# First full version of the fused kernel: layer norm, mLSTM cross-attention with the context, residual, second layer norm and ternary/int8 Hadamard FFN, on five hand-synchronised engine streams

A Trainium2 kernel in raw Bass, reviewed for correctness before it was run.

## The reference

~~~python
import numpy as np
import jax
import jax.numpy as jnp
def _softmax(x, axis=-1):
    return jax.nn.softmax(x, axis=axis)
def _gelu(x):
    return jax.nn.gelu(x, approximate=True)
def _silu(x):
    return jax.nn.silu(x)
def _sigmoid(x):
    return jax.nn.sigmoid(x)
def _layernorm(x, axis=-1, eps=1e-05):
    m = jnp.mean(x, axis=axis, keepdims=True)
    v = jnp.var(x, axis=axis, keepdims=True)
    return (x - m) / jnp.sqrt(v + eps)
def _scatter_add(tgt, idx, src, axis=0):
    return tgt.at[idx].add(src)
def _segment_sum(src, seg, n):
    return jax.ops.segment_sum(src, seg, n)
kernel_name = 'mk_xattn_ffn_d1_seqx_r8_069daa'
def setup_inputs(seed: int=0):
    np.random.seed(seed)
    _w = jnp.asarray
    def _rec_inputs():
        import jax
        import jax.numpy as jnp
        _rk = jax.random.key(seed)
        x = -0.0002928 + 1 * jax.random.normal(jax.random.fold_in(_rk, 1), (8, 128, 256), jnp.float32)
        _lenS = 128 - jax.random.randint(jax.random.fold_in(_rk, 7), (8,), 0, max(1, 128 // 4) + 1, jnp.int32)
        _lenS2 = 128 - jax.random.randint(jax.random.fold_in(_rk, 8), (8,), 0, max(1, 128 // 4) + 1, jnp.int32)
        _ctx_2048P = jax.random.normal(jax.random.fold_in(_rk, 11), (8, 16, 256), jnp.float32)
        _ctx_2048c = jax.random.dirichlet(jax.random.fold_in(_rk, 511), 0.3 * jnp.ones((16,), jnp.float32), (8, 128))
        _ctx_2048t = jnp.einsum('bsk,bkd->bsd', _ctx_2048c, _ctx_2048P)
        _ctx_2048t = _ctx_2048t * jax.lax.rsqrt(jnp.mean(jnp.square(_ctx_2048t)) + 1e-12) * 0.953939
        ctx_2048 = -1.39393e-06 + 0.999914 * (_ctx_2048t + 0.3 * jax.random.normal(jax.random.fold_in(_rk, 611), (8, 128, 256), jnp.float32))
        return (x, ctx_2048)
    x, ctx_2048 = _rec_inputs()
    def _L0_xattn_setup():
        import jax, jax.numpy as jnp
        import numpy as np
        B, S, E, NH = (2, 128, 256, 16)
        DH = E // NH
        EPS = 1e-06
        def _mlstm_forward(q, k, v, Wi, bi, Wf, bf, ln_scale):
            b, s, e = q.shape
            nh = Wi.shape[1]
            dh = e // nh
            x = jnp.concatenate([q, k, v], axis=-1)
            ig = (x @ Wi + bi).transpose(0, 2, 1)[..., None]
            fg = (x @ Wf + bf).transpose(0, 2, 1)[..., None]
            split = lambda t: t.reshape(b, s, nh, dh).transpose(0, 2, 1, 3)
            qh, kh, vh = (split(q), split(k), split(v))
            log_f = jax.nn.log_sigmoid(fg)
            log_f_cum = jnp.concatenate([jnp.zeros((b, nh, 1, 1), q.dtype), jnp.cumsum(log_f, axis=2)], axis=2)
            fg_mat = log_f_cum - jnp.transpose(log_f_cum, (0, 1, 3, 2))
            ltr = jnp.tril(jnp.ones((s, s), dtype=bool))
            log_fg = jnp.where(ltr, fg_mat[:, :, 1:, 1:], -jnp.inf)
            log_D = log_fg + jnp.transpose(ig, (0, 1, 3, 2))
            max_log_D = jnp.max(log_D, axis=-1, keepdims=True)
            D = jnp.exp(log_D - max_log_D)
            qk = jnp.einsum('bhsd,bhtd->bhst', qh, kh) / jnp.sqrt(jnp.asarray(dh, q.dtype))
            C = qk * D
            normalizer = jnp.maximum(jnp.abs(C.sum(-1, keepdims=True)), jnp.exp(-max_log_D))
            Cn = C / (normalizer + EPS)
            h = jnp.einsum('bhst,bhtd->bhsd', Cn, vh)
            mu = h.mean(-1, keepdims=True)
            var = ((h - mu) ** 2).mean(-1, keepdims=True)
            hn = (h - mu) * jax.lax.rsqrt(var + EPS)
            hn = hn * ln_scale.reshape(1, nh, 1, dh)
            return hn.transpose(0, 2, 1, 3).reshape(b, s, e)
        key = jax.random.key(seed)
        ks = jax.random.split(key, 6)
        q = jax.random.normal(ks[0], (B, S, E), dtype=jnp.float32)
        k = jax.random.normal(ks[1], (B, S, E), dtype=jnp.float32)
        v = jax.random.normal(ks[2], (B, S, E), dtype=jnp.float32)
        Wi = jax.random.normal(ks[3], (3 * E, NH), dtype=jnp.float32) * 0.02
        bi = jax.random.normal(ks[4], (NH,), dtype=jnp.float32) * 0.1
        Wf = jax.random.normal(ks[5], (3 * E, NH), dtype=jnp.float32) * 0.02
        bf = jnp.linspace(3.0, 6.0, NH, dtype=jnp.float32)
        ln_scale = jnp.ones((E,), dtype=jnp.float32)
        return {'q': q, 'k': k, 'v': v, 'Wi': Wi, 'bi': bi, 'Wf': Wf, 'bf': bf, 'ln_scale': ln_scale}
    _L0_xattn_all = _L0_xattn_setup()
    _L0_xattn_in = {k: v for k, v in _L0_xattn_all.items() if k in ('Wi', 'bi', 'Wf', 'bf', 'ln_scale')}
    del _L0_xattn_all
    def _L0_ffn_setup():
        import jax, jax.numpy as jnp
        import numpy as np
        ACT_BITS = 8
        EPS = 1e-05
        def act_quant(x, bits=ACT_BITS):
            qb = float(2 ** (bits - 1))
            scale = qb / jnp.clip(jnp.max(jnp.abs(x), axis=-1, keepdims=True), EPS)
            xq = jnp.clip(jnp.round(x * scale), -qb, qb - 1) / scale
            return x + jax.lax.stop_gradient(xq - x)
        def weight_quant(w):
            scale = 1.0 / jnp.clip(jnp.mean(jnp.abs(w)), EPS)
            wq = jnp.clip(jnp.round(w * scale), -1.0, 1.0) / scale
            return w + jax.lax.stop_gradient(wq - w)
        def fwht(x):
            shape = x.shape
            n = shape[-1]
            x = x.reshape(-1, n)
            h = 1
            while h < n:
                x = x.reshape(-1, n // (2 * h), 2, h)
                a, b = (x[..., 0, :], x[..., 1, :])
                x = jnp.stack([a + b, a - b], axis=-2).reshape(-1, n)
                h *= 2
            return (x * (1.0 / np.sqrt(n)).astype(np.float32)).reshape(shape)
        def bitlinear(x, w):
            return jnp.einsum('bsh,oh->bso', act_quant(x), weight_quant(w))
        def h_bitlinear(x, w):
            return jnp.einsum('bsh,oh->bso', act_quant(fwht(x)), weight_quant(w))
        key = jax.random.key(seed)
        k1, k2, k3, k4 = jax.random.split(key, 4)
        H, I = (256, 1024)
        B, S = (4, 256)
        std_in = 1.0 / np.sqrt(H)
        std_mid = 1.0 / np.sqrt(I)
        return {'x': jax.random.normal(k1, (B, S, H), dtype=jnp.float32), 'w_gate': jax.random.normal(k2, (I, H), dtype=jnp.float32) * std_in, 'w_up': jax.random.normal(k3, (I, H), dtype=jnp.float32) * std_in, 'w_down': jax.random.normal(k4, (H, I), dtype=jnp.float32) * std_mid}
    _L0_ffn_all = _L0_ffn_setup()
    _L0_ffn_in = {k: v for k, v in _L0_ffn_all.items() if k in ('w_gate', 'w_up', 'w_down')}
    del _L0_ffn_all
    return {'x': x, 'ctx_2048': ctx_2048, 'L0_xattn_Wi': _L0_xattn_in['Wi'], 'L0_xattn_bi': _L0_xattn_in['bi'], 'L0_xattn_Wf': _L0_xattn_in['Wf'], 'L0_xattn_bf': _L0_xattn_in['bf'], 'L0_xattn_ln_scale': _L0_xattn_in['ln_scale'], 'L0_ffn_w_gate': _L0_ffn_in['w_gate'], 'L0_ffn_w_up': _L0_ffn_in['w_up'], 'L0_ffn_w_down': _L0_ffn_in['w_down']}
def reference(x, ctx_2048, L0_xattn_Wi, L0_xattn_bi, L0_xattn_Wf, L0_xattn_bf, L0_xattn_ln_scale, L0_ffn_w_gate, L0_ffn_w_up, L0_ffn_w_down):
    import jax
    import jax.numpy as jnp
    def _L0_xattn_ref(q, k, v, Wi, bi, Wf, bf, ln_scale):
        import jax, jax.numpy as jnp
        import numpy as np
        B, S, E, NH = (2, 128, 256, 16)
        DH = E // NH
        EPS = 1e-06
        def _mlstm_forward(q, k, v, Wi, bi, Wf, bf, ln_scale):
            b, s, e = q.shape
            nh = Wi.shape[1]
            dh = e // nh
            x = jnp.concatenate([q, k, v], axis=-1)
            ig = (x @ Wi + bi).transpose(0, 2, 1)[..., None]
            fg = (x @ Wf + bf).transpose(0, 2, 1)[..., None]
            split = lambda t: t.reshape(b, s, nh, dh).transpose(0, 2, 1, 3)
            qh, kh, vh = (split(q), split(k), split(v))
            log_f = jax.nn.log_sigmoid(fg)
            log_f_cum = jnp.concatenate([jnp.zeros((b, nh, 1, 1), q.dtype), jnp.cumsum(log_f, axis=2)], axis=2)
            fg_mat = log_f_cum - jnp.transpose(log_f_cum, (0, 1, 3, 2))
            ltr = jnp.tril(jnp.ones((s, s), dtype=bool))
            log_fg = jnp.where(ltr, fg_mat[:, :, 1:, 1:], -jnp.inf)
            log_D = log_fg + jnp.transpose(ig, (0, 1, 3, 2))
            max_log_D = jnp.max(log_D, axis=-1, keepdims=True)
            D = jnp.exp(log_D - max_log_D)
            qk = jnp.einsum('bhsd,bhtd->bhst', qh, kh) / jnp.sqrt(jnp.asarray(dh, q.dtype))
            C = qk * D
            normalizer = jnp.maximum(jnp.abs(C.sum(-1, keepdims=True)), jnp.exp(-max_log_D))
            Cn = C / (normalizer + EPS)
            h = jnp.einsum('bhst,bhtd->bhsd', Cn, vh)
            mu = h.mean(-1, keepdims=True)
            var = ((h - mu) ** 2).mean(-1, keepdims=True)
            hn = (h - mu) * jax.lax.rsqrt(var + EPS)
            hn = hn * ln_scale.reshape(1, nh, 1, dh)
            return hn.transpose(0, 2, 1, 3).reshape(b, s, e)
        return _mlstm_forward(q, k, v, Wi, bi, Wf, bf, ln_scale)
    def _L0_ffn_ref(x, w_gate, w_up, w_down):
        import jax, jax.numpy as jnp
        import numpy as np
        ACT_BITS = 8
        EPS = 1e-05
        def act_quant(x, bits=ACT_BITS):
            qb = float(2 ** (bits - 1))
            scale = qb / jnp.clip(jnp.max(jnp.abs(x), axis=-1, keepdims=True), EPS)
            xq = jnp.clip(jnp.round(x * scale), -qb, qb - 1) / scale
            return x + jax.lax.stop_gradient(xq - x)
        def weight_quant(w):
            scale = 1.0 / jnp.clip(jnp.mean(jnp.abs(w)), EPS)
            wq = jnp.clip(jnp.round(w * scale), -1.0, 1.0) / scale
            return w + jax.lax.stop_gradient(wq - w)
        def fwht(x):
            shape = x.shape
            n = shape[-1]
            x = x.reshape(-1, n)
            h = 1
            while h < n:
                x = x.reshape(-1, n // (2 * h), 2, h)
                a, b = (x[..., 0, :], x[..., 1, :])
                x = jnp.stack([a + b, a - b], axis=-2).reshape(-1, n)
                h *= 2
            return (x * (1.0 / np.sqrt(n)).astype(np.float32)).reshape(shape)
        def bitlinear(x, w):
            return jnp.einsum('bsh,oh->bso', act_quant(x), weight_quant(w))
        def h_bitlinear(x, w):
            return jnp.einsum('bsh,oh->bso', act_quant(fwht(x)), weight_quant(w))
        gate = bitlinear(x, w_gate)
        up = bitlinear(x, w_up)
        intermediate = jax.nn.silu(gate) * up
        return h_bitlinear(intermediate, w_down)
    x = x + _L0_xattn_ref(_layernorm(x, axis=-1), ctx_2048, ctx_2048, L0_xattn_Wi, L0_xattn_bi, L0_xattn_Wf, L0_xattn_bf, L0_xattn_ln_scale)
    x = x + _L0_ffn_ref(_layernorm(x, axis=-1), L0_ffn_w_gate, L0_ffn_w_up, L0_ffn_w_down)
    return x
_drawn_inputs = setup_inputs
def setup_inputs(seed=0):
    import zlib
    import numpy as np
    out = dict(_drawn_inputs(seed))
    spreads = {'L0_xattn_ln_scale': (1.0, 0.2)}
    factors = {'L0_xattn_bi': 64.0, 'L0_xattn_Wf': 3.45}
    for name, (base, spread) in spreads.items():
        noise = np.random.default_rng([zlib.crc32(name.encode()), seed]).standard_normal(out[name].shape)
        drawn = base * np.exp(spread * noise) if base else spread * noise
        out[name] = jnp.asarray(drawn.astype(out[name].dtype))
    for name, factor in factors.items():
        out[name] = (out[name] * factor).astype(out[name].dtype)
    return out
~~~

## The kernel

A first version; none has passed the check yet.

The kernel computes the whole block in one launch, with tokens on partitions and the eight batches as the pipelined loop. The decay matrix comes from a K=15 bf16 matmul of three-way-split gate rows. Head normalisation is folded into centred values and one per-head factor. The FFN works on exact small integers in bf16, with two butterfly stages on the Vector engine and the rest of the 1024-point Hadamard transform on the PE. Every cross-engine dependency is a counted semaphore, and most scratch is double-buffered by batch parity.

~~~python
from contextlib import ExitStack
import numpy as np
import concourse.bass as bass
from concourse import mybir
P = 128
B, S, E, NH = 8, 128, 256, 16
DH = E // NH
I = 1024
NJ = 4
HG = NH // NJ
EC = E // P
IC = I // P
VW = DH + 1
EPS_LN, EPS_M, EPS_Q = 1e-5, 1e-6, 1e-5
QB = 128.0
MAGIC = 12582912.0
LOWEST = -3.0e38
ALU = mybir.AluOpType
ACT = mybir.ActivationFunctionType
AX = mybir.AxisListType
F32 = mybir.dt.float32
BF16 = mybir.dt.bfloat16
def after(eng, sem, count):
    if isinstance(count, int) and count <= 0:
        return
    eng.wait_ge(sem, count)
def build(nc, x_h, ctx_h, ctxt_h, wgate_h, bias_h, ln_h, wg_h, wu_h, wd_h, ident_h, had_h, ind_h, par_h, out_h):
    with ExitStack() as ctx:
        def sb(name, shape, dt=F32):
            return ctx.enter_context(nc.sbuf_tensor(name, shape, dt))
        def sem(name):
            return ctx.enter_context(nc.semaphore(name))
        bank = [ctx.enter_context(nc.psum_tensor(f"bank{i}", [P, 512], F32)) for i in range(4)]
        pair = [ctx.enter_context(nc.psum_tensor(f"pair{i}", [P, 1024], F32)) for i in range(2)]
        bank += [pair[0][:, 0:512], pair[0][:, 512:1024], pair[1][:, 0:512], pair[1][:, 512:1024]]
        x = sb("x", [P, B, E])
        v = sb("v", [P, B * NH, DH])
        ctxt = sb("ctxt", [P, EC, B, S])
        wgate = sb("wgate", [P, 3 * EC, 2 * NH])
        wkv = sb("wkv", [P, EC, 2 * NH])
        bias = sb("bias", [P, 2])
        ln = sb("ln", [P, E])
        ident = sb("ident", [P, P])
        identb = sb("identb", [P, P], BF16)
        had = sb("had", [P, 4 * P])
        ind = sb("ind", [12, HG * S])
        indb = sb("indb", [12, HG * S], BF16)
        par = sb("par", [P, 2])
        ones = sb("ones", [P, P])
        mhalf = sb("mhalf", [P, NH])
        stats = sb("stats", [P, 2, 6])
        mv = sb("mv", [P, 2, 2])
        veps = sb("veps", [P, 2])
        rstd = sb("rstd", [P, 2])
        xn = sb("xn", [P, 2, E])
        qt = sb("qt", [P, EC, B, S])
        logits = sb("logits", [2 * NH, B, S])
        ig = sb("ig", [P, S])
        fg = sb("fg", [P, S])
        fabs = sb("fabs", [P, S])
        fexp = sb("fexp", [P, S])
        fln = sb("fln", [P, S])
        fmin = sb("fmin", [P, S])
        logf = sb("logf", [P, S])
        fcum = sb("fcum", [P, S])
        gm = sb("gm", [P, 2, S])
        mrun = sb("mrun", [P, S])
        mrow = sb("mrow", [P, S])
        parts = sb("parts", [P, 3, 2, S], BF16)
        rest = sb("rest", [P, 2, 2, S])
        enm = sb("enm", [P, B, NH])
        vsum = sb("vsum", [P, B * NH])
        vaug = sb("vaug", [P, B * NH, VW])
        glhs = sb("glhs", [15, B * NJ, S], BF16)
        grhs = sb("grhs", [15, B * NJ, HG * S], BF16)
        qr = sb("qr", [P, 2, EC, S])
        kr = sb("kr", [P, 2, 2, EC, S])
        dt_ = sb("dt", [P, NJ, HG * S])
        cmat = sb("cmat", [P, NJ, HG * S])
        hsq = sb("hsq", [P, 2, NH, DH])
        small = sb("small", [P, 2, 8, NH])
        hout = sb("hout", [P, 2, NH, DH])
        hln = sb("hln", [P, 2, E])
        x1 = sb("x1", [P, B, E])
        stats2 = sb("stats2", [P, 2, 6])
        mv2 = sb("mv2", [P, 2, 2])
        veps2 = sb("veps2", [P, 2])
        rstd2 = sb("rstd2", [P, 2])
        y = sb("y", [P, 2, E])
        tiny = sb("tiny", [P, 2, 8])
        yq = sb("yq", [P, 2, E])
        xq = sb("xq", [P, B, E], BF16)
        stok = sb("stok", [P, B])
        wf = [sb(f"wf{n}", [P, 2048]) for n in range(3)]
        wneg = sb("wneg", [P, 2048], BF16)
        wq = [sb(f"wq{n}", [P, 2048], BF16) for n in range(3)]
        wsum = sb("wsum", [P, 3])
        wmean = sb("wmean", [P, 3])
        wthr = sb("wthr", [P, 2, 3])
        gsc = sb("gsc", [P, B])
        usc = sb("usc", [P, B])
        xqt = sb("xqt", [P, 2, EC, P], BF16)
        sg = sb("sg", [P, 2, I])
        inter = qt[:, 0, :, :].rearrange("p b s -> p (b s)")
        bf1 = cmat[:, 0:2, :].rearrange("p a n -> p (a n)")
        bf2 = cmat[:, 2:4, :].rearrange("p a n -> p (a n)")
        it = dt_[:, 0:2, :].rearrange("p a n -> p (a n)")
        hq = dt_[:, 2:4, :].rearrange("p a n -> p (a n)")
        hqi = sb("hqi", [P, I], BF16)
        hqt = sb("hqt", [P, I], BF16)
        ftiny = sb("ftiny", [P, 2, 6])
        outb = sb("outb", [P, 2, E])
        const_in = sem("const_in")
        wgate_in = sem("wgate_in")
        ctxt_in = sem("ctxt_in")
        x_in = sem("x_in")
        v_in = sem("v_in")
        wf_in = [sem(f"wf_in{n}") for n in range(3)]
        pool_const = sem("pool_const")
        identb_ok = sem("identb_ok")
        indb_ok = sem("indb_ok")
        wkv_ok = sem("wkv_ok")
        stats_ok = sem("stats_ok")
        mv_ok = sem("mv_ok")
        veps_ok = sem("veps_ok")
        rstd_ok = sem("rstd_ok")
        xn_ok = sem("xn_ok")
        qtp_ok = sem("qtp_ok")
        qt_ok = sem("qt_ok")
        logitp_ok = sem("logitp_ok")
        logit_ok = sem("logit_ok")
        gates_in = sem("gates_in")
        gate_step = sem("gate_step")
        fabs_ok = sem("fabs_ok")
        fexp_ok = sem("fexp_ok")
        fln_ok = sem("fln_ok")
        mrow_ok = sem("mrow_ok")
        mrowt_ok = sem("mrowt_ok")
        enm_ok = sem("enm_ok")
        parts_ok = sem("parts_ok")
        ind_in = sem("ind_in")
        glhs_in = sem("glhs_in")
        vsum_ok = sem("vsum_ok")
        vaug_ok = sem("vaug_ok")
        wabs_ok = sem("wabs_ok")
        wtot_ok = sem("wtot_ok")
        wmean_ok = sem("wmean_ok")
        wthr_ok = sem("wthr_ok")
        wneg_ok = sem("wneg_ok")
        wq_ok = sem("wq_ok")
        kq_ok = sem("kq_ok")
        expo_ok = sem("expo_ok")
        exp_ok = sem("exp_ok")
        mask_ok = sem("mask_ok")
        qk_ok = sem("qk_ok")
        c_ok = sem("c_ok")
        pv_ok = sem("pv_ok")
        hsq_ok = sem("hsq_ok")
        den_ok = sem("den_ok")
        dene_ok = sem("dene_ok")
        rden_ok = sem("rden_ok")
        hvar_ok = sem("hvar_ok")
        rden2_ok = sem("rden2_ok")
        hvr_ok = sem("hvr_ok")
        hve_ok = sem("hve_ok")
        hrs_ok = sem("hrs_ok")
        hfac_ok = sem("hfac_ok")
        hout_ok = sem("hout_ok")
        hln_ok = sem("hln_ok")
        x1_ok = sem("x1_ok")
        stats2_ok = sem("stats2_ok")
        mv2_ok = sem("mv2_ok")
        veps2_ok = sem("veps2_ok")
        rstd2_ok = sem("rstd2_ok")
        y_ok = sem("y_ok")
        ymax_ok = sem("ymax_ok")
        yclip_ok = sem("yclip_ok")
        yrec_ok = sem("yrec_ok")
        yk_ok = sem("yk_ok")
        yq_ok = sem("yq_ok")
        xq_ok = sem("xq_ok")
        tokscale_ok = sem("tokscale_ok")
        xqtp_ok = sem("xqtp_ok")
        xqt_ok = sem("xqt_ok")
        gate_ok = sem("gate_ok")
        up_ok = sem("up_ok")
        silu_ok = sem("silu_ok")
        inter_ok = sem("inter_ok")
        bf1_ok = sem("bf1_ok")
        bf2_ok = sem("bf2_ok")
        itp_ok = sem("itp_ok")
        it_ok = sem("it_ok")
        had_ok = sem("had_ok")
        hmax_ok = sem("hmax_ok")
        hclip_ok = sem("hclip_ok")
        hrec_ok = sem("hrec_ok")
        hk_ok = sem("hk_ok")
        hq_ok = sem("hq_ok")
        hqi_ok = sem("hqi_ok")
        hqtp_ok = sem("hqtp_ok")
        hqt_ok = sem("hqt_ok")
        down_ok = sem("down_ok")
        outb_ok = sem("outb_ok")
        out_done = sem("out_done")
        block = ctx.enter_context(nc.Block())
        qk_bank = bank[0:4]
        expo_bank = bank[4:6]
        pv_bank = [bk[:, 0:NH * VW].rearrange("p (h w) -> p h w", w=VW) for bk in bank[6:8]]
        gate2, up2 = bank[0:2], bank[2:4]
        had2, tr2 = pair[0], pair[1]
        @block.sync
        def _(sp):
            sp.dma_start(x[:, 0:2, :], x_h[:, 0:2, :]).then_inc(x_in, 16)
            sp.wait_ge(x_in, 16)
            sp.dma_start(x[:, 2:B, :], x_h[:, 2:B, :]).then_inc(x_in, 16)
            sp.dma_start(ctxt[:, :, :, :], ctxt_h).then_inc(ctxt_in, 16)
            sp.dma_start(v[:, :, :], ctx_h).then_inc(v_in, 16)
            sp.wait_ge(indb_ok, 1)
            sp.dma_start(grhs[0:12, :, :], indb[:, :].rearrange("r (o n) -> r o n", o=1)
                         .to_broadcast([12, B * NJ, HG * S])).then_inc(ind_in, 16)
            for n, w_h in enumerate((wg_h, wu_h, wd_h)):
                sp.dma_start(wf[n][:, :], w_h).then_inc(wf_in[n], 16)
            sp.wait_ge(logit_ok, 2)
            for b in range(B):
                sp.dma_start(fg[NH * b:NH * b + NH, :], logits[NH:2 * NH, b, :]).then_inc(gates_in, 16)
            sp.wait_ge(parts_ok, 3)
            sp.wait_ge(pool_const, 3)
            for n in range(3):
                for h in range(HG):
                    sp.dma_start(glhs[HG * n + h:HG * n + h + 1, :, :], parts[h:P:HG, n, 0, :]
                                 ).then_inc(glhs_in, 16)
            for b in range(B):
                sp.wait_ge(outb_ok, b + 1)
                sp.dma_start(out_h[:, b, :], outb[:, b % 2, :]).then_inc(out_done, 16)
            sp.wait_ge(out_done, 16 * B)
        @block.scalar
        def _(act):
            for dst, src in ((ident[:, :], ident_h), (par[:, :], par_h), (bias[:, :], bias_h), (ind[:, :], ind_h),
                             (ln[:, :], ln_h.to_broadcast([P, E])), (had[:, :], had_h)):
                act.dma_start(dst, src).then_inc(const_in, 16)
            act.dma_start(wgate[:, :, :], wgate_h).then_inc(wgate_in, 16)
            for b in range(B):
                act.wait_ge(qtp_ok, b + 1)
                nc.scalar.copy(qt[:, :, b, :], bank[4 + b % 2][:, 0:E].rearrange("p (c s) -> p c s", c=EC)
                               ).then_inc(qt_ok, 1)
            for hf in range(2):
                act.wait_ge(logitp_ok, hf + 1)
                nc.scalar.copy(logits[:, 4 * hf:4 * hf + 4, :],
                               bank[hf][0:2 * NH, :].rearrange("p (b s) -> p b s", b=4)).then_inc(logit_ok, 1)
            act.wait_ge(logit_ok, 2)
            for b in range(B):
                act.dma_start(ig[NH * b:NH * b + NH, :], logits[0:NH, b, :]).then_inc(gates_in, 16)
            act.wait_ge(gates_in, 16 * 2 * B)
            act.wait_ge(const_in, 16 * 6)
            nc.scalar.activation(fabs[:, :], fg[:, :], ACT.Abs, bias=bias[:, 1:2]).then_inc(fabs_ok, 1)
            act.wait_ge(fabs_ok, 1)
            nc.scalar.activation(fexp[:, :], fabs[:, :], ACT.Exp, scale=-1.0).then_inc(fexp_ok, 1)
            act.wait_ge(fexp_ok, 1)
            nc.scalar.activation(fln[:, :], fexp[:, :], ACT.Ln, bias=1.0).then_inc(fln_ok, 1)
            act.wait_ge(mrowt_ok, 1)
            nc.scalar.activation(enm[:, :, :], bank[2][:, 0:P].rearrange("p (b h) -> p b h", b=B), ACT.Exp,
                                 scale=-1.0).then_inc(enm_ok, 1)
            act.wait_ge(parts_ok, 3)
            act.wait_ge(ind_in, 16)
            for n in range(3):
                act.dma_start(grhs[12 + n:13 + n, :, :].rearrange("r g (h s) -> r (g h) s", h=HG),
                              parts[:, n, 1, :]).then_inc(glhs_in, 16)
            for n in range(3):
                act.wait_ge(wf_in[n], 16)
                if n > 0:
                    act.wait_ge(wabs_ok, n)
                nc.scalar.activation(wneg[:, :], wf[n][:, :], ACT.Abs, accum_out=wsum[:, n:n + 1]
                                     ).then_inc(wabs_ok, 1)
            def square(b):
                act.wait_ge(pv_ok, NJ * (b + 1))
                after(act, hvar_ok, b - 1)
                nc.scalar.activation(hsq[:, b % 2, :, :], pv_bank[b % 2][:, :, 0:DH], ACT.Square
                                     ).then_inc(hsq_ok, 1)
            for b in range(B):
                for j in range(NJ):
                    act.wait_ge(expo_ok, NJ * b + j + 1)
                    after(act, c_ok, NJ * (b - 1) + j + 1)
                    nc.scalar.activation(dt_[:, j, :], expo_bank[j % 2], ACT.Exp).then_inc(exp_ok, 1)
                    if j == 2 and b >= 1:
                        square(b - 1)
            square(B - 1)
            for b in range(B):
                u = b % 2
                act.wait_ge(xqtp_ok, b + 1)
                after(act, up_ok, b - 1)
                nc.scalar.copy(xqt[:, u, :, :], gate2[0].bitcast(BF16)[:, 0:E].rearrange("p (c s) -> p c s", c=EC)
                               ).then_inc(xqt_ok, 1)
                act.wait_ge(gate_ok, b + 1)
                act.wait_ge(tokscale_ok, 2)
                after(act, inter_ok, b - 1)
                for hf in range(2):
                    nc.scalar.activation(sg[:, u, 512 * hf:512 * hf + 512], gate2[hf][:, :], ACT.Silu,
                                         scale=gsc[:, b:b + 1]).then_inc(silu_ok, 1)
                act.wait_ge(itp_ok, b + 1)
                after(act, had_ok, b)
                nc.scalar.copy(it[:, :], tr2[:, :]).then_inc(it_ok, 1)
                act.wait_ge(hk_ok, b + 1)
                after(act, hqi_ok, b)
                nc.scalar.activation(hq[:, :], had2[:, :], ACT.Copy, bias=MAGIC, scale=ftiny[:, u, 3:4]
                                     ).then_inc(hq_ok, 1)
        @block.gpsimd
        def _(pool):
            nc.gpsimd.memset(ones[:, :], 1.0).then_inc(pool_const, 1)
            nc.gpsimd.memset(mhalf[:, :], -0.5).then_inc(pool_const, 1)
            nc.gpsimd.memset(glhs[:, :, :], 1.0).then_inc(pool_const, 1)
            nc.gpsimd.memset(vaug[:, :, DH:VW], 1.0).then_inc(pool_const, 1)
            pool.wait_ge(pool_const, 2)
            for b in range(B):
                u = b % 2
                pool.wait_ge(mv_ok, b + 1)
                after(pool, xn_ok, b - 1)
                nc.gpsimd.tensor_scalar(veps[:, u:u + 1], mv[:, u, 1:2], EPS_LN, 1.0, ALU.add, ALU.mult
                                        ).then_inc(veps_ok, 1)
                pool.wait_ge(veps_ok, b + 1)
                nc.gpsimd.tensor_tensor(rstd[:, u:u + 1], veps[:, u:u + 1], mhalf[:, 0:1], ALU.pow
                                        ).then_inc(rstd_ok, 1)
            pool.wait_ge(vsum_ok, 2)
            pool.wait_ge(pool_const, 4)
            nc.gpsimd.tensor_tensor(vaug[:, :, 0:DH], v[:, :, :],
                                    vsum[:, :].rearrange("p (h o) -> p h o", o=1).to_broadcast([P, B * NH, DH]),
                                    ALU.add).then_inc(vaug_ok, 1)
            def load_kq(b):
                u = b % 2
                after(pool, qk_ok, NJ * (b - 1))
                pool.wait_ge(qt_ok, b + 1)
                nc.gpsimd.tensor_copy(qr[:, u, :, :], qt[:, :, b, :]).then_inc(kq_ok, 1)
                for e in range(2):
                    nc.gpsimd.tensor_scalar(kr[:, u, e, :, :], ctxt[:, :, b, :], par[:, e:e + 1], 1.0,
                                            ALU.mult, ALU.mult).then_inc(kq_ok, 1)
            def select(b, j):
                pool.wait_ge(exp_ok, NJ * b + j + 1)
                d = dt_[:, j, :].rearrange("p (h s) -> p h s", h=HG)
                nc.gpsimd.affine_select(out=d, in_=d, compare_op=ALU.is_ge, fill=0.0, base=0,
                                        pattern=[[0, HG], [1, S]], channel_multiplier=-1).then_inc(mask_ok, 1)
            def head_factor(b):
                u = b % 2
                pool.wait_ge(hvr_ok, b + 1)
                nc.gpsimd.tensor_scalar(small[:, u, 5, :], small[:, u, 4, :], 1.0 / DH, EPS_M, ALU.mult, ALU.add
                                        ).then_inc(hve_ok, 1)
                pool.wait_ge(hve_ok, b + 1)
                nc.gpsimd.tensor_tensor(small[:, u, 6, :], small[:, u, 5, :], mhalf[:, :], ALU.pow
                                        ).then_inc(hrs_ok, 1)
                pool.wait_ge(hrs_ok, b + 1)
                nc.gpsimd.tensor_tensor(small[:, u, 7, :], small[:, u, 6, :], small[:, u, 1, :], ALU.mult
                                        ).then_inc(hfac_ok, 1)
            def residual(b):
                u = b % 2
                pool.wait_ge(hout_ok, b + 1)
                nc.gpsimd.tensor_tensor(hln[:, u, :], hout[:, u, :, :].rearrange("p h d -> p (h d)"), ln[:, :],
                                        ALU.mult).then_inc(hln_ok, 1)
                pool.wait_ge(hln_ok, b + 1)
                nc.gpsimd.tensor_tensor(x1[:, b, :], x[:, b, :], hln[:, u, :], ALU.add).then_inc(x1_ok, 1)
            def rstd_ffn(b):
                u = b % 2
                pool.wait_ge(mv2_ok, b + 1)
                after(pool, yk_ok, 2 * (b - 1))
                nc.gpsimd.tensor_scalar(veps2[:, u:u + 1], mv2[:, u, 1:2], EPS_LN, 1.0, ALU.add, ALU.mult
                                        ).then_inc(veps2_ok, 1)
                pool.wait_ge(veps2_ok, b + 1)
                nc.gpsimd.tensor_tensor(rstd2[:, u:u + 1], veps2[:, u:u + 1], mhalf[:, 0:1], ALU.pow
                                        ).then_inc(rstd2_ok, 1)
            pool.wait_ge(const_in, 16 * 6)
            pool.wait_ge(ctxt_in, 16)
            load_kq(0)
            for b in range(B + 2):
                if b + 1 < B:
                    load_kq(b + 1)
                if b < B:
                    select(b, 0)
                if 0 <= b - 2:
                    residual(b - 2)
                if b < B:
                    select(b, 1)
                if 0 <= b - 2:
                    rstd_ffn(b - 2)
                if b < B:
                    select(b, 2)
                if 0 <= b - 1 < B:
                    head_factor(b - 1)
                if b < B:
                    select(b, 3)
        @block.tensor
        def _(pe):
            pe.wait_ge(const_in, 16 * 6)
            for b in range(B):
                u = b % 2
                pe.wait_ge(xn_ok, b + 1)
                after(pe, qt_ok, b - 1)
                for c in range(EC):
                    last = nc.tensor.transpose(bank[4 + u][:, P * c:P * c + P], xn[:, u, P * c:P * c + P], ident[:, :])
                last.then_inc(qtp_ok, 1)
            pe.wait_ge(wkv_ok, 1)
            pe.wait_ge(ctxt_in, 16)
            for hf in range(2):
                pe.wait_ge(qt_ok, 4 * hf + 4)
                for c in range(EC):
                    nc.tensor.matmul(bank[hf][0:2 * NH, :], wkv[:, c, :], ctxt[:, c, 4 * hf:4 * hf + 4, :],
                                     start=(c == 0), stop=False)
                for c in range(EC):
                    last = nc.tensor.matmul(bank[hf][0:2 * NH, :], wgate[:, c, :], qt[:, c, 4 * hf:4 * hf + 4, :],
                                            start=False, stop=(c == EC - 1))
                last.then_inc(logitp_ok, 1)
            pe.wait_ge(mrow_ok, 1)
            nc.tensor.transpose(bank[2][:, 0:P], mrow[:, :], ident[:, :]).then_inc(mrowt_ok, 1)
            pe.wait_ge(wabs_ok, 3)
            pe.wait_ge(pool_const, 1)
            nc.tensor.matmul(bank[3][:, 0:3], ones[:, :], wsum[:, :], start=True, stop=True).then_inc(wtot_ok, 1)
            def exponent(b, j):
                after(pe, exp_ok, NJ * b + j - 1)
                g = NJ * b + j
                nc.tensor.matmul(expo_bank[j % 2], glhs[:, g, :], grhs[:, g, :], start=True, stop=True
                                 ).then_inc(expo_ok, 1)
            def scores(b, j):
                u = b % 2
                after(pe, c_ok, NJ * (b - 1) + j + 1)
                pe.wait_ge(kq_ok, 3 * (b + 1))
                rows = slice(32 * j, 32 * j + 32)
                for c in range(EC):
                    for e in range(2):
                        h = 2 * c + e
                        last = nc.tensor.matmul(qk_bank[j][:, S * h:S * h + S], kr[rows, u, e, c, :],
                                                qr[rows, u, c, :], start=True, stop=True)
                last.then_inc(qk_ok, 1)
            def values(b, j):
                pe.wait_ge(c_ok, NJ * b + j + 1)
                after(pe, hout_ok, b - 1)
                for h in range(HG):
                    last = nc.tensor.matmul(pv_bank[b % 2][:, HG * j + h, :], cmat[:, j, S * h:S * h + S],
                                            vaug[:, NH * b + HG * j + h, :], start=True, stop=True)
                last.then_inc(pv_ok, 1)
            pe.wait_ge(glhs_in, 16 * 3 * (HG + 1))
            pe.wait_ge(ind_in, 16)
            pe.wait_ge(enm_ok, 1)
            pe.wait_ge(wmean_ok, 1)
            pe.wait_ge(logit_ok, 2)
            pe.wait_ge(vaug_ok, 1)
            order = [(b, j) for b in range(B) for j in range(NJ)]
            for n, (b, j) in enumerate(order):
                exponent(b, j)
                scores(b, j)
                if n >= 2:
                    values(*order[n - 2])
            values(*order[-2])
            values(*order[-1])
            def tokens_up(b):
                u = b % 2
                pe.wait_ge(xq_ok, b + 1)
                pe.wait_ge(identb_ok, 1)
                after(pe, silu_ok, 2 * b)
                for c in range(EC):
                    last = nc.tensor.transpose(gate2[0].bitcast(BF16)[:, P * c:P * c + P],
                                               xq[:, b, P * c:P * c + P], identb[:, :])
                last.then_inc(xqtp_ok, 1)
                pe.wait_ge(xqt_ok, b + 1)
                for banks, n, done in ((gate2, 0, gate_ok), (up2, 1, up_ok)):
                    if n == 1:
                        after(pe, inter_ok, b)
                    for hf in range(2):
                        for c in range(EC):
                            last = nc.tensor.matmul(banks[hf][:, :], xqt[:, u, c, :],
                                                    wq[n][:, I * c + 512 * hf:I * c + 512 * hf + 512],
                                                    start=(c == 0), stop=(c == EC - 1))
                    last.then_inc(done, 1)
            def hadamard(b):
                pe.wait_ge(bf2_ok, 2 * (b + 1))
                after(pe, outb_ok, b)
                for k in range(IC):
                    last = nc.tensor.transpose(tr2[:, P * k:P * k + P], bf2[:, P * k:P * k + P], ident[:, :])
                last.then_inc(itp_ok, 1)
                pe.wait_ge(it_ok, b + 1)
                after(pe, hq_ok, b)
                for k in range(0, IC, 2):
                    for m in range(2):
                        last = nc.tensor.matmul(had2[:, P * k:P * k + 2 * P], it[:, P * (k + m):P * (k + m) + P],
                                                had[:, 2 * P * m:2 * P * m + 2 * P], start=(m == 0), stop=(m == 1))
                last.then_inc(had_ok, 1)
            def down(b):
                pe.wait_ge(hqi_ok, b + 1)
                for k in range(IC):
                    last = nc.tensor.transpose(tr2.bitcast(BF16)[:, P * k:P * k + P], hqi[:, P * k:P * k + P],
                                               identb[:, :])
                last.then_inc(hqtp_ok, 1)
                pe.wait_ge(hqt_ok, b + 1)
                for k in range(IC):
                    last = nc.tensor.matmul(tr2[:, 512:512 + E], hqt[:, P * k:P * k + P],
                                            wq[2][:, E * k:E * k + E], start=(k == 0), stop=(k == IC - 1))
                last.then_inc(down_ok, 1)
            pe.wait_ge(c_ok, NJ * B)
            pe.wait_ge(exp_ok, NJ * B)
            pe.wait_ge(hout_ok, B)
            pe.wait_ge(wq_ok, 3)
            tokens_up(0)
            for b in range(B):
                hadamard(b)
                if b + 1 < B:
                    tokens_up(b + 1)
                down(b)
        @block.vector
        def _(dve):
            for b in range(B):
                u = b % 2
                if b == 0 or b == 2:
                    dve.wait_ge(x_in, 16 * (b // 2 + 1))
                if u == 1:
                    continue
                for k in range(2):
                    nc.vector.bn_stats(stats[:, k, :], x[:, b + k, :]).then_inc(stats_ok, 1)
                for k in range(2):
                    dve.wait_ge(stats_ok, b + k + 1)
                    after(dve, veps_ok, b + k - 1)
                    nc.vector.bn_aggr(mv[:, k, :], stats[:, k, :]).then_inc(mv_ok, 1)
                for k in range(2):
                    dve.wait_ge(rstd_ok, b + k + 1)
                    dve.wait_ge(mv_ok, b + k + 1)
                    after(dve, qtp_ok, b + k - 1)
                    chunked = xn[:, k, :].rearrange("p (c j r) -> p j c r", j=NJ, c=EC)
                    nc.vector.tensor_scalar(chunked, x[:, b + k, :].rearrange("p (j c r) -> p j c r", j=NJ, c=EC), mv[:, k, 0:1], rstd[:, k:k + 1],
                                            ALU.subtract, ALU.mult).then_inc(xn_ok, 1)
            dve.wait_ge(const_in, 16 * 6)
            nc.vector.tensor_copy(indb[:, :], ind[:, :]).then_inc(indb_ok, 1)
            nc.vector.tensor_copy(identb[:, :], ident[:, :]).then_inc(identb_ok, 1)
            dve.wait_ge(wgate_in, 16)
            nc.vector.tensor_tensor(wkv[:, :, :], wgate[:, EC:2 * EC, :], wgate[:, 2 * EC:3 * EC, :], ALU.add
                                    ).then_inc(wkv_ok, 1)
            dve.wait_ge(v_in, 16)
            nc.vector.tensor_reduce(vsum[:, :], v[:, :, :], AX.X, ALU.add).then_inc(vsum_ok, 1)
            dve.wait_ge(vsum_ok, 1)
            nc.vector.tensor_scalar(vsum[:, :], vsum[:, :], -1.0 / DH, None, ALU.mult).then_inc(vsum_ok, 1)
            dve.wait_ge(gates_in, 16 * 2 * B)
            nc.vector.tensor_scalar(fmin[:, :], fg[:, :], bias[:, 1:2], 0.0, ALU.add, ALU.min
                                    ).then_inc(gate_step, 1)
            dve.wait_ge(gate_step, 1)
            dve.wait_ge(fln_ok, 1)
            nc.vector.tensor_tensor(logf[:, :], fmin[:, :], fln[:, :], ALU.subtract).then_inc(gate_step, 1)
            dve.wait_ge(gate_step, 2)
            dve.wait_ge(pool_const, 1)
            nc.vector.tensor_tensor_scan(fcum[:, :], ones[:, :], logf[:, :], 0.0, ALU.mult, ALU.add
                                         ).then_inc(gate_step, 1)
            dve.wait_ge(gate_step, 3)
            nc.vector.scalar_tensor_tensor(out=gm[:, 0, :], in0=ig[:, :], scalar=bias[:, 0:1], in1=fcum[:, :],
                                           op0=ALU.add, op1=ALU.subtract).then_inc(gate_step, 1)
            dve.wait_ge(gate_step, 4)
            nc.vector.tensor_tensor_scan(mrun[:, :], gm[:, 0, :], gm[:, 0, :], LOWEST, ALU.max, ALU.max
                                         ).then_inc(gate_step, 1)
            dve.wait_ge(gate_step, 5)
            nc.vector.tensor_tensor(mrow[:, :], mrun[:, :], fcum[:, :], ALU.add).then_inc(mrow_ok, 1)
            nc.vector.tensor_scalar(gm[:, 1, :], mrun[:, :], -1.0, None, ALU.mult).then_inc(gate_step, 1)
            dve.wait_ge(gate_step, 6)
            src = gm
            for n in range(3):
                cur = gm[:, :, :] if n == 0 else rest[:, n - 1, :, :]
                nc.vector.tensor_copy(parts[:, n, :, :], cur).then_inc(parts_ok, 1)
                if n < 2:
                    dve.wait_ge(parts_ok, n + 1)
                    nc.vector.tensor_tensor(rest[:, n, :, :], cur, parts[:, n, :, :], ALU.subtract
                                            ).then_inc(gate_step, 1)
                    dve.wait_ge(gate_step, 7 + n)
            dve.wait_ge(wtot_ok, 1)
            nc.vector.tensor_scalar(wmean[:, :], bank[3][:, 0:3], 1.0 / (E * I), EPS_Q, ALU.mult, ALU.max
                                    ).then_inc(wmean_ok, 1)
            dve.wait_ge(wmean_ok, 1)
            nc.vector.tensor_scalar(wthr[:, 0, :], wmean[:, :], 0.5, None, ALU.mult).then_inc(wthr_ok, 1)
            nc.vector.tensor_scalar(wthr[:, 1, :], wmean[:, :], -0.5, None, ALU.mult).then_inc(wthr_ok, 1)
            dve.wait_ge(wthr_ok, 2)
            def quantise_weight(n):
                after(dve, wq_ok, n)
                nc.vector.tensor_scalar(wneg[:, :], wf[n][:, :], wthr[:, 1, n:n + 1], None, ALU.is_lt
                                        ).then_inc(wneg_ok, 1)
                dve.wait_ge(wneg_ok, n + 1)
                nc.vector.scalar_tensor_tensor(out=wq[n][:, :], in0=wf[n][:, :], scalar=wthr[:, 0, n:n + 1],
                                               in1=wneg[:, :], op0=ALU.is_gt, op1=ALU.subtract
                                               ).then_inc(wq_ok, 1)
            def weighted(b, j):
                dve.wait_ge(mask_ok, NJ * b + j + 1)
                dve.wait_ge(qk_ok, NJ * b + j + 1)
                after(dve, pv_ok, NJ * (b - 1) + j + 1)
                nc.vector.tensor_tensor(cmat[:, j, :], qk_bank[j][:, :], dt_[:, j, :], ALU.mult).then_inc(c_ok, 1)
            def head_stats(b):
                u = b % 2
                sm = small[:, u, :, :]
                dve.wait_ge(pv_ok, NJ * (b + 1))
                if b == 0:
                    dve.wait_ge(enm_ok, 1)
                after(dve, hfac_ok, b - 1)
                nc.vector.scalar_tensor_tensor(out=sm[:, 0, :], in0=pv_bank[u][:, :, DH], scalar=-1.0,
                                               in1=enm[:, b, :], op0=ALU.mult, op1=ALU.max
                                               ).then_inc(den_ok, 1)
                dve.wait_ge(hsq_ok, b + 1)
                nc.vector.tensor_reduce(sm[:, 2, :], hsq[:, u, :, :], AX.X, ALU.add).then_inc(hvar_ok, 1)
                dve.wait_ge(den_ok, 2 * b + 1)
                nc.vector.tensor_tensor(sm[:, 0, :], pv_bank[u][:, :, DH], sm[:, 0, :], ALU.max
                                        ).then_inc(den_ok, 1)
                dve.wait_ge(den_ok, 2 * b + 2)
                nc.vector.tensor_scalar(sm[:, 0, :], sm[:, 0, :], EPS_M, None, ALU.add).then_inc(dene_ok, 1)
                dve.wait_ge(dene_ok, b + 1)
                nc.vector.reciprocal(sm[:, 1, :], sm[:, 0, :]).then_inc(rden_ok, 1)
                dve.wait_ge(rden_ok, b + 1)
                nc.vector.tensor_tensor(sm[:, 3, :], sm[:, 1, :], sm[:, 1, :], ALU.mult).then_inc(rden2_ok, 1)
                dve.wait_ge(rden2_ok, b + 1)
                dve.wait_ge(hvar_ok, b + 1)
                nc.vector.tensor_tensor(sm[:, 4, :], sm[:, 3, :], sm[:, 2, :], ALU.mult).then_inc(hvr_ok, 1)
            def head_out(b):
                u = b % 2
                dve.wait_ge(hfac_ok, b + 1)
                after(dve, hln_ok, b - 1)
                f = small[:, u, 7, :].rearrange("p (h o) -> p h o", o=1).to_broadcast([P, NH, DH])
                nc.vector.tensor_tensor(hout[:, u, :, :], pv_bank[u][:, :, 0:DH], f, ALU.mult
                                        ).then_inc(hout_ok, 1)
            def ffn_stats(b):
                u = b % 2
                dve.wait_ge(x1_ok, b + 1)
                nc.vector.bn_stats(stats2[:, u, :], x1[:, b, :]).then_inc(stats2_ok, 1)
                dve.wait_ge(stats2_ok, b + 1)
                nc.vector.bn_aggr(mv2[:, u, :], stats2[:, u, :]).then_inc(mv2_ok, 1)
                dve.wait_ge(mv2_ok, b + 1)
                nc.vector.tensor_scalar(y[:, u, :], x1[:, b, :], mv2[:, u, 0:1], None, ALU.subtract
                                        ).then_inc(y_ok, 1)
                dve.wait_ge(y_ok, b + 1)
                nc.vector.tensor_reduce(tiny[:, u, 0:1], y[:, u, :], AX.X, ALU.max, apply_absolute_value=True
                                        ).then_inc(ymax_ok, 1)
            def quantise_tokens(b):
                u = b % 2
                ti = tiny[:, u, :]
                dve.wait_ge(rstd2_ok, b + 1)
                dve.wait_ge(ymax_ok, b + 1)
                nc.vector.tensor_scalar(ti[:, 1:2], ti[:, 0:1], rstd2[:, u:u + 1], EPS_Q, ALU.mult, ALU.max
                                        ).then_inc(yclip_ok, 1)
                dve.wait_ge(yclip_ok, b + 1)
                nc.vector.reciprocal(ti[:, 2:3], ti[:, 1:2]).then_inc(yrec_ok, 1)
                nc.vector.tensor_scalar(stok[:, b:b + 1], ti[:, 1:2], 1.0 / QB, None, ALU.mult).then_inc(yk_ok, 1)
                dve.wait_ge(yrec_ok, b + 1)
                nc.vector.tensor_scalar(ti[:, 3:4], ti[:, 2:3], rstd2[:, u:u + 1], QB, ALU.mult, ALU.mult
                                        ).then_inc(yk_ok, 1)
                dve.wait_ge(yk_ok, 2 * (b + 1))
                nc.vector.tensor_scalar(yq[:, u, :], y[:, u, :], ti[:, 3:4], MAGIC, ALU.mult, ALU.add
                                        ).then_inc(yq_ok, 1)
                dve.wait_ge(yq_ok, b + 1)
                nc.vector.tensor_scalar(xq[:, b, :], yq[:, u, :], MAGIC, QB - 1, ALU.subtract, ALU.min
                                        ).then_inc(xq_ok, 1)
            for b in range(B + 2):
                if b < B:
                    weighted(b, 0)
                if 0 <= b - 2:
                    ffn_stats(b - 2)
                if b < B:
                    weighted(b, 1)
                if 0 <= b - 1 < B:
                    head_stats(b - 1)
                if b < B:
                    weighted(b, 2)
                if 0 <= b - 2:
                    quantise_tokens(b - 2)
                if b < B:
                    weighted(b, 3)
                if 0 <= b - 1 < B:
                    head_out(b - 1)
                if b < 3:
                    quantise_weight(b)
            dve.wait_ge(yk_ok, 2 * B)
            nc.vector.tensor_scalar(gsc[:, :], stok[:, :], wmean[:, 0:1], None, ALU.mult).then_inc(tokscale_ok, 1)
            nc.vector.tensor_scalar(usc[:, :], stok[:, :], wmean[:, 1:2], 1.0 / 32.0, ALU.mult, ALU.mult
                                    ).then_inc(tokscale_ok, 1)
            dve.wait_ge(tokscale_ok, 2)
            def product(b):
                dve.wait_ge(silu_ok, 2 * (b + 1))
                dve.wait_ge(up_ok, b + 1)
                after(dve, bf1_ok, 2 * b)
                for hf in range(2):
                    last = nc.vector.tensor_tensor(inter[:, 512 * hf:512 * hf + 512], up2[hf][:, :],
                                                   sg[:, b % 2, 512 * hf:512 * hf + 512], ALU.mult)
                last.then_inc(inter_ok, 1)
            def butterflies(b):
                dve.wait_ge(inter_ok, b + 1)
                after(dve, bf2_ok, 2 * b)
                nc.vector.tensor_tensor(bf1[:, 0:512], inter[:, 0:512], inter[:, 512:I], ALU.add
                                        ).then_inc(bf1_ok, 1)
                nc.vector.tensor_tensor(bf1[:, 512:I], inter[:, 0:512], inter[:, 512:I], ALU.subtract
                                        ).then_inc(bf1_ok, 1)
                dve.wait_ge(bf1_ok, 2 * (b + 1))
                after(dve, itp_ok, b)
                s4 = bf1[:, :].rearrange("p (a m n) -> p m a n", a=2, m=2)
                d4 = bf2[:, :].rearrange("p (a m n) -> p m a n", a=2, m=2)
                nc.vector.tensor_tensor(d4[:, 0, :, :], s4[:, 0, :, :], s4[:, 1, :, :], ALU.add
                                        ).then_inc(bf2_ok, 1)
                nc.vector.tensor_tensor(d4[:, 1, :, :], s4[:, 0, :, :], s4[:, 1, :, :], ALU.subtract
                                        ).then_inc(bf2_ok, 1)
            def hidden_scale(b):
                u = b % 2
                ft = ftiny[:, u, :]
                dve.wait_ge(had_ok, b + 1)
                nc.vector.tensor_reduce(ft[:, 0:1], had2[:, :], AX.X, ALU.max, apply_absolute_value=True
                                        ).then_inc(hmax_ok, 1)
                dve.wait_ge(hmax_ok, b + 1)
                nc.vector.tensor_scalar(ft[:, 1:2], ft[:, 0:1], usc[:, b:b + 1], EPS_Q, ALU.mult, ALU.max
                                        ).then_inc(hclip_ok, 1)
                dve.wait_ge(hclip_ok, b + 1)
                nc.vector.reciprocal(ft[:, 2:3], ft[:, 1:2]).then_inc(hrec_ok, 1)
                nc.vector.tensor_scalar(ft[:, 4:5], ft[:, 1:2], wmean[:, 2:3], 1.0 / QB, ALU.mult, ALU.mult
                                        ).then_inc(hrec_ok, 1)
                dve.wait_ge(hrec_ok, 2 * (b + 1))
                nc.vector.tensor_scalar(ft[:, 3:4], ft[:, 2:3], usc[:, b:b + 1], QB, ALU.mult, ALU.mult
                                        ).then_inc(hk_ok, 1)
            def hidden_ints(b):
                dve.wait_ge(hq_ok, b + 1)
                after(dve, hqtp_ok, b)
                nc.vector.tensor_scalar(hqi[:, :], hq[:, :], MAGIC, QB - 1, ALU.subtract, ALU.min
                                        ).then_inc(hqi_ok, 1)
                dve.wait_ge(hqtp_ok, b + 1)
                after(dve, down_ok, b)
                nc.vector.tensor_copy(hqt[:, :], tr2.bitcast(BF16)[:, 0:I]).then_inc(hqt_ok, 1)
            def result(b):
                u = b % 2
                dve.wait_ge(down_ok, b + 1)
                after(dve, out_done, 16 * (b - 1))
                nc.vector.scalar_tensor_tensor(out=outb[:, u, :], in0=tr2[:, 512:512 + E],
                                               scalar=ftiny[:, u, 4:5], in1=x1[:, b, :], op0=ALU.mult,
                                               op1=ALU.add).then_inc(outb_ok, 1)
            product(0)
            butterflies(0)
            for b in range(B):
                hidden_scale(b)
                if b + 1 < B:
                    product(b + 1)
                hidden_ints(b)
                result(b)
                if b + 1 < B:
                    butterflies(b + 1)
def kernel(**inputs):
    import concourse.bacc as bacc
    from concourse.bass_utils import run_bass_kernel_spmd as run
    f = {k: np.asarray(a) for k, a in inputs.items()}
    rows = np.arange(E).reshape(NJ, EC, 32).transpose(1, 0, 2).reshape(EC, P)
    ctx_n = f["ctx_2048"]
    wif = np.concatenate([f["L0_xattn_Wi"], f["L0_xattn_Wf"]], axis=1).reshape(3, E, 2 * NH)
    i128 = np.arange(P)
    parity = (i128[:, None] & i128[None, :])
    bits = np.zeros_like(parity)
    for n in range(7):
        bits ^= (parity >> n) & 1
    h128 = (1 - 2 * bits).astype(np.float32)
    arrays = {
        "x_in_dram": f["x"].transpose(1, 0, 2),
        "ctx_in_dram": ctx_n.transpose(1, 0, 2).reshape(S, B * NH, DH),
        "ctxt_in_dram": ctx_n[:, :, rows].transpose(3, 2, 0, 1),
        "wgate_in_dram": wif[:, rows, :].reshape(3 * EC, P, 2 * NH).transpose(1, 0, 2),
        "bias_in_dram": np.stack([np.tile(f["L0_xattn_bi"], B), np.tile(f["L0_xattn_bf"], B)], axis=1),
        "ln_in_dram": f["L0_xattn_ln_scale"].reshape(1, E),
        "wg_in_dram": f["L0_ffn_w_gate"].T.reshape(EC, P, I).transpose(1, 0, 2).reshape(P, EC * I),
        "wu_in_dram": f["L0_ffn_w_up"].T.reshape(EC, P, I).transpose(1, 0, 2).reshape(P, EC * I),
        "wd_in_dram": f["L0_ffn_w_down"].T.reshape(IC, P, E).transpose(1, 0, 2).reshape(P, IC * E),
        "ident_in_dram": np.eye(P, dtype=np.float32),
        "had_in_dram": np.concatenate([h128, h128, h128, -h128], axis=1),
        "ind_in_dram": np.repeat(np.tile(np.eye(HG, dtype=np.float32), (3, 1)), S, axis=1),
        "par_in_dram": np.stack([(i128 // DH) % 2 == 0, (i128 // DH) % 2 == 1], axis=1).astype(np.float32)
        / np.float32(np.sqrt(DH)),
    }
    arrays = {k: np.ascontiguousarray(a) for k, a in arrays.items()}
    nc = bacc.Bacc("TRN2", target_bir_lowering=False, num_devices=1)
    args = [nc.dram_tensor(k, a.shape, mybir.dt.from_np(a.dtype), kind="ExternalInput").ap()
            for k, a in arrays.items()]
    out = nc.dram_tensor("out_dram", (S, B, E), F32, kind="ExternalOutput").ap()
    build(nc, *args, out)
    r = run(nc, [arrays], core_ids=[0])
    return np.ascontiguousarray(r.results[0]["out_dram"].transpose(1, 0, 2))
~~~

## The check

The check is the build for the chip, then a run in the instruction-level simulator with its race detector on. The run must end, and the outputs must be finite and agree with the reference within bounds. The ways it can end:

A. it passes
B. a data race: two accesses to the same memory (SBUF, PSUM or DRAM) that nothing orders, a PSUM bank conflict among them
C. a semaphore race: a wait that different increments can meet, or an increment or clear that is not ordered with a wait and can change what the wait sees
D. deadlock or hang: instructions wait on each other for ever, whether the build finds the cycle, the simulator stops, or the run times out
E. NaN or inf turns up in an output or on the way
F. wrong values: finite, but they differ from the reference by more than the check allows
G. a read of memory that was never written or still holds another tile's data, or an access out of bounds
H. the build refuses the kernel: no space, an operand or instruction that the hardware rules do not allow, or a check of the builder such as low-precision accumulation
I. the chip stops the program with an error

## The review, before the run

**Space.** The SBUF tensors, padded to 32 bytes, add up to about 210,944 bytes per partition. The Trainium skill's SBUF page leaves about 212,992, so they fit narrowly. PSUM is four single banks plus two pairs, exactly 16 KiB. About 94 semaphores are used.

**Setup.** `const_in` (96), `gates_in` (8+8 DMAs, 256) and `glhs_in` (12+3 DMAs, 240) are waited on only at their full totals. `wf_in` has one semaphore per weight. The two `x` loads share `x_in`, but `sp.wait_ge(x_in, 16)` completes the first before the second is issued. The memset of `glhs` is ordered before its row DMAs by `pool_const` 3. Banks 0–5 are released by `logit_ok`, `enm_ok`, `wmean_ok` and `qt_ok` before attention reuses them.

**Attention loop.**
- The `expo_bank` reuse wait `NJ*b+j-1` is exact for two banks.
- `qk_bank[j]`, `dt_[j]` and `cmat[j]` are released by `c_ok` or `pv_ok` at `NJ*(b-1)+j+1`.
- `kr`/`qr` are released by `qk_ok` at `NJ*(b-1)`.
- `values` waits for `hout_ok` b-1 before reusing its bank.
- `head_stats(b-1)` needs `values(b-1,3)`, which the PE issues at step 4b+1. That step needs only weighted products already done. `square(b-1)` needs exponent (b,2), which does not wait on `head_stats`. No cycle was found, and the drain trips b=8 and b=9 balance.

**FFN.** `inter`, `bf1`, `bf2`, `it` and `hq` alias `qt`, `cmat` and `dt_`. The PE waits on `c_ok`, `exp_ok` and `hout_ok`, together with its earlier `kq_ok` waits, and so orders these reuses transitively. The down projection uses the second bank of `tr2`, and `hadamard(b)` waits for `outb_ok` b. The order `hadamard(b)`, `tokens_up(b+1)`, `down(b)` agrees with the Vector order `hidden_scale(b)`, `product(b+1)`, `hidden_ints(b)`.

**Numerics and layout.** The `rows` permutation matches the `chunked` view, the head parity masks and the gate weights. The `s >= t` select is the right causal side. Masked exponents should reach roughly e^27, which stays finite. The signs in `had` and the block order match a natural-order transform. Three bf16 parts keep the exponent near fp32 accuracy.

**Doubtful: Scalar and Vector reads of one PV bank.** The first `den_ok` instruction reads `pv_bank[u][:, :, DH]` before `dve.wait_ge(hsq_ok, b + 1)`. Meanwhile `square(b)` reads the same bank after the same `pv_ok`. The Trainium skill's PSUM page counts read against read on one bank and quadrant as a collision. This is a fault on the chip, but a detector may look only at pairs that include a write.

**Least trusted: `out_done`.** `result(b)` reuses `outb[:, b % 2, :]` behind `after(dve, out_done, 16 * (b - 1))`. The sync stream waits only on `outb_ok` before each output DMA and never for an earlier one to finish.

At b=2 the wait is for 16. Output DMA 0 was released by `outb_ok` 1 and DMA 1 by `outb_ok` 2, both before this wait. Nothing orders all the increments of DMA 0 before those of DMA 1, so up to 32 increments compete for the threshold. Sixteen can come from a mixture of the two, while DMA 0 still reads `outb[:, 0, :]`.

The same holds at every b from 2 to 7, because `result(b-1)` only proved DMAs up to b-3 done. The Trainium skill's DMA page says completion is not FIFO per issuing engine and warns about exactly this shared count. One semaphore per slot, or a sync wait between DMAs as `x_in` has, would close it.

**Build risks.** The DMAs pair `[1,32,128]` with `[32,128]`, `bitcast` is called on tensor handles, and Copy takes a float bias with a pointer scale. All look intended, but none can be confirmed from the code.

Chances: A 15, B 17, C 46, D 2, E 2, F 6, G 2, H 9, I 1.

Forecast: C

## The result

The version failed with a data race.

~~~text
PsumBankConflict: PSUM bank conflict (core 0): Activation READ(pair1) and the earlier DVE READ(pair1) both use PSUM bank 6, partitions 0-31, and nothing orders them: the earlier instruction is DVE instruction #53 and engine Activation is only synchronized with DVE instructions through #48. Two engines may not access one 2048-byte PSUM bank within the same 32-partition quadrant at the same time, reads included and whether or not their bytes overlap (here partitions 0-127 on DVE and 0-127 on Activation): the bank is one single-ported RAM per partition and the hardware does not arbitrate. On trn2 the NEFF runs to completion and NRT reports TRAINIUM_NC_ERROR_TYPE_PSUM_COLLISION (NRT_EXEC_COMPLETED_WITH_ERR, code 1004), a colliding read can return corrupted data and a colliding Activation or DVE write is mostly dropped; measured for every pairing of a PE write, an Activation read or write and a DVE read or write in one block, clean across quadrants and across banks. Order the two with a semaphore wait, or put them on different banks. (neuron-cc's scheduler fences such pairs, in a pass concourse does not run; Tile serializes the accesses to each PSUM bank.)
Prior Instruction I-1695 : DVE TensorScalarPtr wait:S[enm_ok]>=1 out=[dt.float32@small_set:[[256, 128], [1, 16]]] in=[dt.float32@pair1_set+16:[[1024, 128], [17, 16]], -1, dt.float32@enm_set:[[128, 128], [1, 16]]] op0=AluOpType.mult reverse0=False op1=AluOpType.max reverse1=False apply_transpose=False is_tensor_scalar_addr=False is_scalar_tensor_tensor=True is_tensor_tensor_scan=False negate_second_output=False  update:S[den_ok]++1
Current Instruction I-180 : ACT Activation wait:S[pv_ok]>=4 out=[dt.float32@hsq_set:[[512, 128], [1, 256]]] in=[dt.float32@pair1_set:[[1024, 128], [17, 16], [1, 16]], 0, 1, 0] func=ActivationFunctionType.Square  update:S[hsq_ok]++1
~~~

## The repair

A later version passed the same check. Against the failing version:

~~~diff
--- before.py
+++ after.py
@@ -201,7 +201,7 @@
         hqt_ok = sem("hqt_ok")
         down_ok = sem("down_ok")
         outb_ok = sem("outb_ok")
-        out_done = sem("out_done")
+        out_done = [sem(f"out_done{u}") for u in range(2)]
         block = ctx.enter_context(nc.Block())
         qk_bank = bank[0:4]
         expo_bank = bank[4:6]
@@ -231,8 +231,9 @@
                                  ).then_inc(glhs_in, 16)
             for b in range(B):
                 sp.wait_ge(outb_ok, b + 1)
-                sp.dma_start(out_h[:, b, :], outb[:, b % 2, :]).then_inc(out_done, 16)
-            sp.wait_ge(out_done, 16 * B)
+                sp.dma_start(out_h[:, b, :], outb[:, b % 2, :]).then_inc(out_done[b % 2], 16)
+            for u in range(2):
+                sp.wait_ge(out_done[u], 16 * B // 2)
         @block.scalar
         def _(act):
             for dst, src in ((ident[:, :], ident_h), (par[:, :], par_h), (bias[:, :], bias_h), (ind[:, :], ind_h),
@@ -587,10 +588,10 @@
                 if b == 0:
                     dve.wait_ge(enm_ok, 1)
                 after(dve, hfac_ok, b - 1)
+                dve.wait_ge(hsq_ok, b + 1)
                 nc.vector.scalar_tensor_tensor(out=sm[:, 0, :], in0=pv_bank[u][:, :, DH], scalar=-1.0,
                                                in1=enm[:, b, :], op0=ALU.mult, op1=ALU.max
                                                ).then_inc(den_ok, 1)
-                dve.wait_ge(hsq_ok, b + 1)
                 nc.vector.tensor_reduce(sm[:, 2, :], hsq[:, u, :, :], AX.X, ALU.add).then_inc(hvar_ok, 1)
                 dve.wait_ge(den_ok, 2 * b + 1)
                 nc.vector.tensor_tensor(sm[:, 0, :], pv_bank[u][:, :, DH], sm[:, 0, :], ALU.max
@@ -716,7 +717,7 @@
             def result(b):
                 u = b % 2
                 dve.wait_ge(down_ok, b + 1)
-                after(dve, out_done, 16 * (b - 1))
+                after(dve, out_done[u], 16 * (b // 2))
                 nc.vector.scalar_tensor_tensor(out=outb[:, u, :], in0=tr2[:, 512:512 + E],
                                                scalar=ftiny[:, u, 4:5], in1=x1[:, b, :], op0=ALU.mult,
                                                op1=ALU.add).then_inc(outb_ok, 1)
~~~

## Which parts matter

Each of these was run through the same check:

- only the part of the repair at lines 590 to 590 (from `nc.vector.scalar_tensor_tensor(out=sm[:, 0, :], in0=pv_bank[u][:, :, D`) of the failing version: failed with a semaphore race ("SemaphoreRace: DVE (I-2216) waits for semaphore $193 out_done >= 16, which can be met by SP (I-86) (incremented it to 16) and also by SP (I-88) (incremented it to 32): on hardware the wait may pass after either.")
- only the part of the repair at lines 593 to 593 (from `dve.wait_ge(hsq_ok, b + 1)`) of the failing version: read memory that it had not written, or went out of bounds ("RuntimeError: Attempt to read data for sbuf tensor hsq (id: 50) accessed memory that's uninitialized")
- the repair without its part at lines 590 to 590 (from `nc.vector.scalar_tensor_tensor(out=sm[:, 0, :], in0=pv_bank[u][:, :, D`) of the failing version: read memory that it had not written, or went out of bounds ("RuntimeError: Attempt to read data for sbuf tensor hsq (id: 50) accessed memory that's uninitialized")
- the repair without its part at lines 593 to 593 (from `dve.wait_ge(hsq_ok, b + 1)`) of the failing version: passed the check

## Why

**The fault.** Two engines read one PSUM bank after the same event, and nothing orders one read against the other.

`pv_bank[0]` is a view of `bank[6]`, which is `pair[1][:, 0:512]`. With four single banks and `pair[0]` before it, that is PSUM bank 6, the bank in the message.

- **Scalar engine:** `square(b)` waits on `act.wait_ge(pv_ok, NJ * (b + 1))`, then squares `pv_bank[b % 2][:, :, 0:DH]` and increments `hsq_ok`.
- **Vector engine:** `head_stats(b)` waits on `dve.wait_ge(pv_ok, NJ * (b + 1))`. Its first `scalar_tensor_tensor` then reads `pv_bank[u][:, :, DH]`. Only after that instruction comes `dve.wait_ge(hsq_ok, b + 1)`.

The printed pair is at b = 0. The Scalar instruction waits `S[pv_ok]>=4`, which is NJ * (0 + 1). The Vector instruction waits `S[enm_ok]>=1`, which the Vector stream emits only under `if b == 0` in `head_stats`. Its input `pair1_set+16` with step 17 is column DH of each head. The Scalar input covers the first 16 of each 17 columns.

The two reads share no bytes. They share bank 6 and all 128 partitions, and the rule goes by bank and quadrant, reads included. In the simulated order the Vector read came first. When the Scalar read arrived, the Scalar engine was synchronised with the Vector engine only through #48, and the Vector read was #53.

The code has the same gap in every batch, since both waits use the same count for every b. Only the b = 0 pair is printed.

**What cures it.** The part of the repair at line 590 puts `dve.wait_ge(hsq_ok, b + 1)` before the first `scalar_tensor_tensor`. `hsq_ok` is incremented when the square completes, so the Vector read now starts after the Scalar read of that bank has ended. This is real ordering and does not merely silence the check.

It adds no new dependency for `head_stats` as a whole, because the same wait already stood one instruction later. The other Vector reads through `pv_bank`, the second `den_ok` instruction and `head_out`, follow it in Vector order.

The runs decide this:

- With only the line 590 part, the bank conflict is gone and the run stops later, on `out_done`.
- The repair without its line 593 part passes, so deleting the old wait is tidying. With the wait moved up, the old one is redundant.
- Without the line 590 part, whether the rest of the repair is present or the line 593 part is applied alone, no `hsq_ok` wait is left in `head_stats`. The `tensor_reduce` then reads unwritten `hsq`.

**A second fault, hidden behind the first.** The `out_done` changes have nothing to do with bank 6, but they are needed to pass. The line 590 run failed on `out_done >= 16`, which is `16 * (b - 1)` at b = 2. Output DMAs 0 and 1 have both been released by then, and either can meet the threshold.

The repair gives each `outb` slot its own semaphore. At b = 2 the wait is `out_done[0]` ≥ 16, and only DMA 0 can have incremented it, since DMA 2 waits for `result(2)`. The final waits, 16 * 8 // 2 = 64 per slot, match four DMAs each.

**Not settled.** The `out_done` changes alone, without the line 590 part, were not run. Whether the two reads actually overlap in time on hardware is also not shown.

## On a chip

Yes, if the two reads meet in time: the tool message says the hardware does not arbitrate, that the run ends with code 1004 and that a colliding read can return corrupted data, which here would spoil `hsq` or the denominators. This rests on that message and on the PSUM page cited in the review, which measured a Scalar read against a Vector read of one bank and quadrant. No chip run of this kernel is shown.

## The review in hindsight

The review found the exact pair: the first `den_ok` instruction ahead of `dve.wait_ge(hsq_ok, b + 1)`, against `square(b)` after the same `pv_ok`. It also stated that read against read counts as a collision. It then set the finding aside with "a detector may look only at pairs that include a write", gave B 17, and forecast C.

That sentence leaned on a possible limit of the checker that nothing supported. The rule it had just cited includes reads against reads, and letter B lists a PSUM bank conflict among its cases.

Order in the code also pointed to which fault the run would reach first. The bank pair meets at b = 0 in the attention loop, while the `out_done` wait first has a positive count in `result(2)`, long after that loop.

Its `out_done` analysis was correct. The run with only the line 590 part failed there, at the threshold of 16 that the review computed for b = 2. So it named the cause, but chose the letter of the second fault.

## What to carry to other kernels

For every PSUM bank and 32-partition quadrant, list all PE, Scalar and Vector accesses, reads included, and check that something, such as a semaphore wait on completion, orders any two on different engines, even when their columns are disjoint. Two consumers released by the same producer semaphore are not ordered with each other by it. A completion wait placed after the first instruction that touches the shared bank comes too late for that instruction. When several faults are found, rank them by when the run reaches them, and give each in-flight DMA slot its own semaphore.
